# A change to a kernel

A Trainium2 kernel in raw Bass. Each change is traced through the code before it is run; then its result is given, and at the end why.

## The inputs

The reference program's inputs, by name, type and shape:

~~~text
L0_attn_x: float32 [4, 1024, 256]
L0_attn_w_q: float32 [256, 256]
L0_attn_w_k: float32 [256, 64]
L0_attn_w_v: float32 [256, 64]
L0_attn_w_o: float32 [256, 256]
L0_attn_attn_norm_w: float32 [256]
L0_attn_moe_norm_w: float32 [256]
L0_attn_gate_w: float32 [256, 8]
L0_attn_w1: float32 [8, 256, 128]
L0_attn_w3: float32 [8, 256, 128]
L0_attn_w2: float32 [8, 128, 256]
L0_ffn_gate_w: float32 [704, 256]
L0_ffn_up_w: float32 [704, 256]
L0_ffn_down_w: float32 [256, 704]
L0_ffn_gate_s: float32 [704]
L0_ffn_up_s: float32 [704]
L0_ffn_down_s: float32 [256]
~~~

## The kernel

This version passes the check below. Parts that the changes do not touch are left out, as marked.

~~~python
from contextlib import ExitStack
import numpy as np
import concourse.bass as bass
from concourse import mybir
P = 128
F32 = mybir.dt.float32
F32R = mybir.dt.float32r
BF16 = mybir.dt.bfloat16
ALU = mybir.AluOpType
ACT = mybir.ActivationFunctionType
AX_X = mybir.AxisListType.X
B, L, D = 4, 1024, 256
NH, NKV, HD = 16, 4, 16
NE, INTER = 8, 128
FI = 704
EPS = 1e-5
SCALE = HD ** -0.5
ROPE_BASE = 10000.0
TILES = L // P
CH = 512
CHUNKS = L // CH
CT = CH // P
KD = D // P
FM = -(-FI // P)
FIP = FM * P
GH = NH // NKV
QK = (NH + NKV) * HD
QKV = QK + NKV * HD
NEG = -1e30
TERMS = [(0, 0), (0, 1), (1, 0), (1, 1), (0, 2), (2, 0)]
SROWS = len(TERMS) * HD
MROWS = 3
QH = NH // 2
VW = 32
def smax_units(c):
    units = []
    for qt in range(c * CT, (c + 1) * CT):
        for k0 in range(0, (qt + 1) * P, CH):
            kn = min(CH, (qt + 1) * P - k0)
            n = min(GH, CH // kn)
            units += [(qt, list(range(j, j + n)), k0, kn) for j in range(0, GH, n)]
    return units
GROUPS = [(g, c) for c in range(CHUNKS) for g in range(NKV)]
def turn_of(g, c):
    return c * NKV + g
def attention_plan():
    todo, due = [], []
    for g, c in GROUPS:
        for u in range(len(smax_units(c))):
            todo.append(("max", g, c, u))
            due = [(n - 1, s) for n, s in due]
            todo += [s for n, s in due if n == 0]
            due = [(n, s) for n, s in due if n]
        due.append((MROW_BEHIND, ("mrow", g, c)))
    last_row = due[-1][1]
    plan, todo = todo[:LEAD], todo[LEAD:]
    steps = [(g, c, kt) for g, c in GROUPS for kt in range((c + 1) * CT)]
    cost = [(300 + CH - max(0, kt - c * CT) * P) if (g, c, kt) <= LAST_MAX or c == 0 or g < LAST_MAX[0] else 0
            for g, c, kt in steps]
    total, spent = sum(cost), 0
    for (g, c, kt), w in zip(steps, cost):
        before = GROUPS[turn_of(g, c) - 1] if (g, c) != (0, 0) else None
        plan.append(("score", g, c, kt))
        if kt:
            plan.append(("value", g, c, kt - 1))
        elif before:
            plan.append(("value", *before, (before[1] + 1) * CT - 1))
        if kt == 2 and before:
            plan.append(("turn", *before))
        plan += BESIDE_SCORES.get((g, c, kt), [])
        plan += todo[len(todo) * spent // total:len(todo) * (spent + w) // total]
        spent += w
        if (g, c, kt) == LAST_ROW:
            plan.append(last_row)
    plan.append(("value", NKV - 1, CHUNKS - 1, CHUNKS * CT - 1))
    plan.append(("turn", NKV - 1, CHUNKS - 1))
    return plan
LEAD = 41
MROW_BEHIND = 4
LAST_MAX = (NKV - 2, 1, 4)
LAST_ROW = (NKV - 2, 1, 5)
SLOTS = 5
NORM_JOBS = 4
BESIDE_SCORES = {
    (0, 1, 3): [("ao", 0, 0)], (0, 1, 4): [("ao_lo", 0, 0)], (0, 1, 5): [("ao", 0, 1)], (0, 1, 6): [("ao_lo", 0, 1)],
    (0, 1, 7): [("wo", 0, 0), ("resx", 0, 0)],
    (1, 1, 0): [("res", 0, 0)], (1, 1, 1): [("stt", 0, 0)], (1, 1, 3): [("wo", 0, 1), ("resx", 0, 1)],
    (1, 1, 4): [("res", 0, 1)], (1, 1, 5): [("stt", 0, 1)], (1, 1, 6): [("r2", 0)], (1, 1, 7): [("hm", 0, 0)],
    (2, 1, 0): [("hm", 0, 1)], (2, 1, 3): [("hmt", 0, 0)], (2, 1, 4): [("hmt_lo", 0, 0)], (2, 1, 5): [("hmt", 0, 1)],
    (2, 1, 6): [("hmt_lo", 0, 1)], (2, 1, 7): [("lg", 0)],
    (3, 1, 3): [("lt", 0), ("route", 0, 0)], (3, 1, 4): [("route", 0, 1)], (3, 1, 5): [("e", 0), ("route", 0, 2)],
    (3, 1, 6): [("route", 0, 3)], (3, 1, 7): [("ct", 0), ("ct_out", 0)],
}
BESIDE_EXPERTS = {
# ... lines 95 to 105 left out
EARLY_FROM, EARLY = 6, 6
def early_steps(plan, j):
    lead = [s for s in plan if s[0] != "score"][:next(n for n, s in enumerate(plan) if s[0] == "score")]
    part = lead[EARLY * (j - EARLY_FROM):EARLY * (j - EARLY_FROM + 1)] if j >= EARLY_FROM else []
    return part[:2], part[2:]
def micro_steps(steps):
    main, side, out = [], [], []
    for s in steps:
        if s[0] == "score":
            main += [s + (0,), s + (1,)]
        elif s[0] == "value":
            main.append(s)
        else:
            side.append(s)
    for n, s in enumerate(main):
        out += [s] + side[len(side) * n // len(main):len(side) * (n + 1) // len(main)]
    return out if main else side
def segments(plan):
    cuts = [n for n, s in enumerate(plan) if s[0] == "score"] + [len(plan)]
    return [plan[:cuts[0]]] + [plan[a:b] for a, b in zip(cuts, cuts[1:])]
class Count:
    def __init__(self, sem, per, base=0):
        self.sem, self.per, self.base = sem, per, base
    def at(self, b, k):
        return b * self.per + (k + self.base)
def build(nc, x, w_q, w_k, w_v, w_o, attn_w, moe_w, gate_w, w1, w3, w2,
          fg_w, fu_w, fd_w, fg_s, fu_s, fd_s, cos2, sin2, out):
    plan = attention_plan()
    units = [smax_units(c) for c in range(CHUNKS)]
    order = {}
    for step in plan:
        order[step] = sum(1 for s in order if s[0] == step[0])
    N_MAX, N_STEP = sum(1 for s in plan if s[0] == "max"), sum(1 for s in plan if s[0] == "score")
    N_HALF = NKV * CHUNKS
    spare = {s: n for n, s in enumerate(s for s in plan if s[0] in ("max", "mrow", "turn"))}
    N_SPARE = len(spare)
# ... lines 142 to 144 left out
    def bank_of(s):
        return 1 if s == last_turn else spare[s] % 2
    ctx = ExitStack()
    with ctx:
        def sb(name, shape, dt):
            return ctx.enter_context(nc.sbuf_tensor(name, shape, dt))
        def sem(name):
            return ctx.enter_context(nc.semaphore(name))
        def count(name, per, base=0):
            return Count(sem(name), per, base)
        def pair(name, shape):
            return [sb(name + "_hi", shape, F32R), sb(name + "_lo", shape, F32R)]
# ... lines 157 to 189 left out
        gsil = sb("gsil", [P, TILES, D], F32)
        vt = sb("vt", [P, TILES, NKV, VW], F32)
        mxa = sb("mxa", [P, 2, GH, TILES], F32)
        mxb = sb("mxb", [P, 2, GH, CT], F32)
# ... lines 194 to 204 left out
        def shared(*stages):
            made, sizes = [], []
            for stage in stages:
                with ExitStack() as here:
                    got, size = [], 0
                    for name, shape, dt in stage:
                        got.append(here.enter_context(nc.sbuf_tensor(name, shape, dt)))
                        size += int(np.prod(shape[1:])) * (2 if dt == BF16 else 4)
                made.append(got)
                sizes.append(size)
            ctx.enter_context(nc.sbuf_tensor("hold_" + stages[0][0][0], [P, max(sizes)], mybir.dt.uint8))
            return made
        ((stage_w,), (qs, ks), (aoT_hi, aoT_lo, hm, x1, lgT, sgm)) = shared(
            [("stage_w", [P, SLOTS, 2048], F32)],
            [("qs", [P, CHUNKS, NH, CH], BF16), ("ks", [P, NKV, L], BF16)],
            [("aoT_hi", [P, KD, CH], F32R), ("aoT_lo", [P, KD, CH], F32R),
             ("hm", [P, CT, D], F32), ("x1", [P, TILES, D], F32), ("lgT", [NE, CHUNKS, CH], F32), ("sgm", [P, 2, CH], F32)])
        ((pexp,), (xn, sgf, hd_hi, hd_lo), (_, gu_hi, gu_lo)) = shared(
            [("pexp", [P, 4, 2, CH], F32)],
            [("xn", [P, CT, D], F32), ("sgf", [P, 2, CH], F32),
             ("hd_hi", [P, 2, CH], F32R), ("hd_lo", [P, 2, CH], F32R)],
            [("below_gu", [P, CT, D], F32), ("gu_hi", [P, 3, CH], F32R), ("gu_lo", [P, 3, CH], F32R)])
        ((qkT,), (hmT_hi, hmT_lo)) = shared(
            [("qkT", [P, 9, L], BF16)],
            [("hmT_hi", [P, KD, L], F32R), ("hmT_lo", [P, KD, L], F32R)])
        ((ao, ot), (qk, ra, rb, rr)) = shared(
            [("ao", [P, TILES, D], F32), ("ot", [P, 2, CH], F32)],
            [("qk", [P, 4, QK], F32), ("ra", [P, 2, QK], F32), ("rb", [P, 2, QK], F32),
             ("rr", [P, 2, 3, P], F32)])
        low_row = sgf[0:1, 0, 0:P]
        gsT = gsil[:, :, :].rearrange("p t d -> p (t d)").rearrange("p (k l) -> p k l", k=KD)
        aoT, gu, hd, hmT = [aoT_hi, aoT_lo], [gu_hi, gu_lo], [hd_hi, hd_lo], [hmT_hi, hmT_lo]
        ps_spare = ctx.enter_context(nc.psum_tensor("ps_spare", [P, 2, 512], F32))
        ps_main = ctx.enter_context(nc.psum_tensor("ps_main", [P, 4, 512], F32))
        ps_acc = ctx.enter_context(nc.psum_tensor("ps_acc", [P, 2, 512], F32))
        w_in = [sem(f"w_in{i}") for i in range(SLOTS)]
        norm_in = sem("norm_in")
        x_second = [sem(f"x_second{i}") for i in range(4)]
        small_in = sem("small_in")
        ffn_low_max = sem("ffn_low_max")
        low_max_in = sem("low_max_in")
        low_flag = sem("low_flag")
        w_hi_done = sem("w_hi_done")
# ... lines 248 to 267 left out
        parts_out = count("parts_out", TILES)
        stack_in = [[count(f"stack_in{a}{c}", 16 * len(TERMS) * (2 - a)) for c in range(CHUNKS)] for a in range(2)]
        fg_ps = count("fg_ps", CHUNKS * FM)
        fu_ps = count("fu_ps", CHUNKS * FM)
# ... lines 272 to 285 left out
        exp_done = count("exp_done", 2 * N_STEP)
        N_DIAG = NKV * CHUNKS * CT
        tri_done = count("tri_done", 2 * N_DIAG)
        pv_done = count("pv_done", N_STEP)
# ... lines 290 to 309 left out
        N_EX = CHUNKS * NE
# ... lines 311 to 325 left out
        DCHAIN, PCHAIN = DCHAIN_PER, PCHAIN_PER
        x_v = x.rearrange("b (t p) d -> b p t d", p=P)
        out_v = out.rearrange("b (t p) d -> b p t d", p=P)
        staged = [
            ("wqkv", wqkv, KD * QKV, "norm_a"),
            ("fgate", fgate, KD * FIP, None),
            ("fup", fup, KD * FIP, None),
            ("fdown", fdown, FM * D, None),
            ("wo", wo, KD * D, None),
            ("wgate", wgate, KD * NE, "norm_m"),
            ("wg1", wg1, KD * NE * INTER, "norm_m"),
            ("wu3", wu3, KD * NE * INTER, "norm_m"),
            ("wd2", wd2, NE * D, None),
        ]
        LOADS = {"wqkv": 3, "fgate": 1, "fup": 1, "fdown": 2, "wo": 1, "wgate": 1,
                 "wg1": KD, "wu3": KD, "wd2": 1}
        SLOT_OF = {name: n % SLOTS for n, (name, *_) in enumerate(staged)}
        def landed(name):
            n = [s[0] for s in staged].index(name)
            return 16 * sum(LOADS[staged[m][0]] for m in range(n % SLOTS, n + 1, SLOTS))
        def flat(t):
            return t[:, :, :].rearrange("p a b -> p (a b)") if len(t.shape) == 3 else \
                t[:, :, :, :].rearrange("p a b c -> p (a b c)")
        def turned(half, src):
            views = []
            for k in range(KD):
                i, o = src[:, k * QKV:(k + 1) * QKV], half[:, k, :]
                for a in range(2):
                    c = slice(a * P, (a + 1) * P)
                    views.append((o[:, c].rearrange("p (r h) -> p r h", r=HD), i[:, c].rearrange("p (h r) -> p r h", r=HD), k))
                c = slice(NH * HD, QK)
                views.append((o[:, c].rearrange("p (r h) -> p r h", r=HD), i[:, c].rearrange("p (h r) -> p r h", r=HD), k))
                views.append((o[:, QK:QKV], i[:, QK:QKV], k))
            return views
        def split_views(name, half, src):
            if name == "wqkv":
                return [(o, i, norm_a[:, k:k + 1]) for o, i, k in turned(half, src)]
            if name in ("wgate", "wg1", "wu3"):
                n = src.shape[1] // KD
                return [(flat(half)[:, k * n:(k + 1) * n], src[:, k * n:(k + 1) * n], norm_m[:, k:k + 1])
                        for k in range(KD)]
            return [(flat(half), src, None)]
        def blocks(t):
            return (t[:, 0:NH * HD].rearrange("p (a r h) -> p a r h", a=2, r=HD),
                    t[:, NH * HD:QK].rearrange("p (a r h) -> p a r h", a=1, r=HD))
        def gate_bank(c, u):
            return ps_main[:, 2 + u, :] if c else ps_spare[:, 1, :]
        def side(kind, c, n=0):
            if c:
                return ps_spare[:, 1, :]
            if kind in ("lt", "ct"):
                return ps_spare[:, 0, :]
            return ps_acc[:, {"ao": 1, "wo": 1 - n, "hmt": 1, "lg": 1}[kind], :]
        def wait_apart(eng, sem, value):
            if not isinstance(value, int):
                value = eng.to_reg(value)
                eng.wait_ge(consts, 1)
            eng.wait_ge(sem, value)
        block = ctx.enter_context(nc.Block())
        @block.sync
        def _(sp):
            for i in range(4):
                sp.dma_start(xr[:, i, :], x_v[0, :, i, :]).then_inc(x_in[i].sem, 16)
            sp.dma_start(norm_a[:, :], attn_w.rearrange("(k p) -> p k", p=P),
# ... lines 390 to 392 left out
            def second_chunk():
                for i in range(4):
                    sp.dma_start(gsil[:, i, :], x_v[0, :, 4 + i, :]).then_inc(x_second[i], 16)
            def small():
                sp.dma_start(cos_t[:, :, :], cos2.rearrange("(t p) n -> p t n", p=P)).then_inc(small_in, 16)
                sp.dma_start(down_s[:, :], fd_s.rearrange("(k p) -> p k", p=P),
                             allow_slow_non_contiguous=True).then_inc(small_in, 16)
                sp.dma_start(sin_t[:, :, :], sin2.rearrange("(t p) n -> p t n", p=P)).then_inc(small_in, 16)
                for t, s in ((scale_g, fg_s), (scale_u, fu_s)):
                    sp.dma_start(t[:, 0:FM - 1], s[0:(FM - 1) * P].rearrange("(m p) -> p m", p=P),
                                 allow_slow_non_contiguous=True).then_inc(small_in, 16)
                    n = FI - (FM - 1) * P
                    sp.dma_start(t[0:n, FM - 1:FM], s[(FM - 1) * P:FI].rearrange("(m p) -> p m", m=1),
                                 allow_slow_non_contiguous=True).then_inc(small_in, 16)
# ... lines 407 to 457 left out
            def body(b, last):
# ... lines 459 to 463 left out
                for c in range(CHUNKS):
                    wait_apart(sp, parts_out.sem, parts_out.at(b, (c + 1) * CT))
                    for a in range(2):
                        for t, (qp, kp) in enumerate(TERMS):
                            r, x = slice(t * HD, (t + 1) * HD), slice(c * CH, (c + 1) * CH)
                            if a == 0:
                                sp.dma_start(ks[r, :, x], qkT[P - NKV * HD:P, 3 * kp + 2, x])\
                                    .then_inc(stack_in[a][c].sem, 16)
                            sp.dma_start(qs[r, c, a * QH:(a + 1) * QH, :], qkT[:, 3 * qp + a, x])\
                                .then_inc(stack_in[a][c].sem, 16)
                for s in plan:
                    if s[0] == "mrow":
# ... lines 476 to 493 left out
        def _(pool):
            def stage(name, k):
                return stage_w[:, SLOT_OF[name], 0:k * (FIP if k == KD else D)].rearrange("p (k n) -> p k n", k=k)
# ... lines 497 to 502 left out
            def link(ins):
                n[0] += 1
                ins.then_inc(pchain0, 1)
                pool.wait_ge(pchain0, n[0])
# ... lines 507 to 510 left out
            def factors(b, c, link):
                t = slice(c * CT, (c + 1) * CT)
                wait_apart(pool, st_done.sem, st_done.at(b, c + 1))
                link(nc.gpsimd.tensor_scalar(ptmp[:, 0:CT], mv[:, t, 1], EPS, None, ALU.add))
                link(nc.gpsimd.tensor_tensor(rstd[:, t], ptmp[:, 0:CT], half_neg[:, 0:CT], ALU.pow))
                link(nc.gpsimd.tensor_tensor(nmr[:, t], mv[:, t, 0], rstd[:, t], ALU.mult))
                nc.gpsimd.tensor_scalar(nmr[:, t], nmr[:, t], -1.0, None, ALU.mult).then_inc(rstd_done.sem, 1)
                link(nc.gpsimd.tensor_tensor(ptmp[:, 4:8], rstd[:, t], rstd[:, t], ALU.mult))
                link(nc.gpsimd.tensor_tensor(ptmp[:, 4:8], ptmp[:, 4:8], mv[:, t, 1], ALU.mult))
                link(nc.gpsimd.tensor_scalar(ptmp[:, 4:8], ptmp[:, 4:8], EPS, None, ALU.add))
                nc.gpsimd.tensor_tensor(ratt[:, t], ptmp[:, 4:8], half_neg[:, 0:CT], ALU.pow)\
                    .then_inc(ratt_done.sem, 1)
# ... lines 523 to 540 left out
            def body(b):
                k = [0]
                def link(ins):
                    k[0] += 1
                    ins.then_inc(pchain, 1)
                    wait_apart(pool, pchain, b * PCHAIN + k[0])
                def rope(i):
                    pool.wait_ge(qkv_out.sem, qkv_out.at(b, i + 1))
                    if i >= 2:
                        pool.wait_ge(rope_done.sem, rope_done.at(b, i - 1))
                    cos = cos_t[:, i, :].rearrange("p (a r h) -> p a r h", a=1, h=1)
                    for o, s in zip(blocks(ra[:, i % 2, :]), blocks(qk[:, i % 4, :])):
                        last = nc.gpsimd.tensor_tensor(o, s, cos.to_broadcast(list(o.shape)), ALU.mult)
                    last.then_inc(ra_done.sem, 1)
                def pool_side(steps):
                    for kind, *at in steps:
                        if kind == "r2":
                            c, = at
                            pool.wait_ge(st2_done.sem, st2_done.at(b, c + 1))
                            link(nc.gpsimd.tensor_tensor(ptmp2[:, c, :], mv2[:, c, :, 0], mv2[:, c, :, 0], ALU.mult))
                            link(nc.gpsimd.tensor_tensor(ptmp2[:, c, :], ptmp2[:, c, :], mv2[:, c, :, 1], ALU.add))
                            link(nc.gpsimd.tensor_scalar(ptmp2[:, c, :], ptmp2[:, c, :], EPS, None, ALU.add))
                            nc.gpsimd.tensor_tensor(r2[:, c, :], ptmp2[:, c, :], half_neg[:, 0:CT], ALU.pow)\
                                .then_inc(r2_done.sem, 1)
                        elif kind == "stats":
                            factors(b, at[0], link)
                def ones_below_k():
                    pool.wait_ge(w_lo_done, len(staged))
                    pool.wait_ge(flo_done.sem, flo_done.at(b, TILES))
                    pool.wait_ge(ra_done.sem, ra_done.at(b, TILES))
                    nc.gpsimd.memset(ks[SROWS:SROWS + MROWS, :, :], 1.0).then_inc(ones_done, 1)
                    pool.wait_ge(ones_done, 1)
                rope(0)
                rope(1)
                for j in range(CHUNKS * FM):
                    for i in (2 * j + 2, 2 * j + 3):
                        if i < TILES:
                            rope(i)
                    if b == 0 and j == TILES:
                        ones_below_k()
                    pool.wait_ge(fhi_done.sem, fhi_done.at(b, j + 1))
                    if j >= 2:
                        pool.wait_ge(fd_ps.sem, fd_ps.at(b, j - 1))
                    nc.gpsimd.tensor_tensor(hd_lo[:, j % 2, :], sgf[:, j % 2, :], hd_hi[:, j % 2, :].bitcast(F32),
                                            ALU.subtract).then_inc(flo_done.sem, 1)
                for s in late:
                    pool_side([s])
                    if s[0] == "score" and s[3] >= s[2] * CT:
                        for pr in range(2):
                            n = 2 * order[s] + pr
                            wait_apart(pool, exp_done.sem, exp_done.at(b, n + 1))
                            v = pexp[:, n % 4, :, 0:P]
                            nc.gpsimd.affine_select(out=v, in_=v, compare_op=ALU.is_ge, fill=0.0, base=0,
                                                    pattern=[[0, 2], [1, P]], channel_multiplier=-1)\
                                .then_inc(tri_done.sem, 1)
                for n in range(N_EX):
                    pool_side(BESIDE_EXPERTS.get((n, "a"), []))
                    pool.wait_ge(mhi_done.sem, mhi_done.at(b, n + 1))
                    if n >= 3:
                        pool.wait_ge(md_ps.sem, md_ps.at(b, n - 2))
                    nc.gpsimd.tensor_tensor(gu_lo[:, n % 3, :], sgm[:, n % 2, :], gu_hi[:, n % 3, :].bitcast(F32),
                                            ALU.subtract).then_inc(mlo_done.sem, 1)
                    pool_side(BESIDE_EXPERTS.get((n, "b"), []))
                assert k[0] == PCHAIN, k[0]
            for b in range(B):
                body(b)
        @block.scalar
        def _(act):
            def take_norm(b, q, bank):
                c, k = divmod(q, KD)
                act.wait_ge(xt_ps.sem, xt_ps.at(b, q + 1))
                nc.scalar.activation(xnT[0][:, k, c * CH:(c + 1) * CH], ps_spare[:, bank, :], ACT.Copy)\
                    .then_inc(xhi_done.sem, 1)
            def high(n):
                name, halves, cols, _ = staged[n]
                act.wait_ge(w_in[n % SLOTS], landed(name))
                for o, i, factor in split_views(name, halves[0], stage_w[:, n % SLOTS, 0:cols]):
                    last = nc.scalar.activation(o, i, ACT.Copy, scale=1.0 if factor is None else factor)
                last.then_inc(w_hi_done, 1)
            act.wait_ge(norm_in, 16 * 2)
# ... lines 621 to 630 left out
            def preload(n, function):
                nc.scalar.activation(unread[:, n:n + 1], half_neg[:, 0:1], function)
            def body(b):
                def take_qkv(i):
                    act.wait_ge(qkv_ps.sem, qkv_ps.at(b, i + 1))
                    if i >= 4:
                        act.wait_ge(parts_ps.sem, parts_ps.at(b, i - 3))
                    if i == 0:
                        act.wait_ge(ratt_done.sem, ratt_done.at(b, 0))
                    nc.scalar.activation(qk[:, i % 4, :], ps_spare[:, 0, 0:QK], ACT.Copy, scale=ratt[:, i:i + 1])
                    nc.scalar.activation(vt[:, i, :, 0:HD],
                                         ps_spare[:, 0, QK:QKV].rearrange("p (h e) -> p h e", e=HD),
                                         ACT.Copy, scale=ratt[:, i:i + 1]).then_inc(qkv_out.sem, 1)
                def part_hi(i):
                    act.wait_ge(parts_ps.sem, parts_ps.at(b, i + 1))
                    nc.scalar.activation(qkT[:, 0:3, i * P:(i + 1) * P],
                                         ps_spare[:, 1, 0:3 * P].rearrange("p (a t) -> p a t", a=3), ACT.Copy)\
                        .then_inc(phi_done.sem, 1)
                def part_mid(i):
                    act.wait_ge(pr_done.sem, pr_done.at(b, i + 1))
                    nc.scalar.activation(qkT[:, 3:6, i * P:(i + 1) * P], rr[:, i % 2, :, :], ACT.Copy)\
                        .then_inc(pmid_done.sem, 1)
                def ffn_tail(c):
                    act.wait_ge(fd_ps.sem, fd_ps.at(b, (c + 1) * FM))
                    if c == 0:
                        wait_apart(act, fin_done.sem, fin_done.at(b, 0))
                    for k in range(KD):
                        last = nc.scalar.activation(gsT[:, k, c * CH:(c + 1) * CH], ps_acc[:, k, :], ACT.Silu,
                                                    scale=down_s[:, k:k + 1])
                    last.then_inc(gsil_done.sem, 1)
# ... lines 661 to 663 left out
                for j in range(CHUNKS * FM):
# ... lines 665 to 674 left out
                    if j >= 2:
                        act.wait_ge(flo_done.sem, flo_done.at(b, j - 1))
                    nc.scalar.activation(sgf[:, j % 2, :], ps_main[:, j % 2, :], ACT.Silu, scale=scale_g[:, m:m + 1])\
                        .then_inc(fsil_done.sem, 1)
                    if 1 <= j <= TILES // 2:
# ... lines 680 to 688 left out
                ffn_tail(CHUNKS - 1)
                preload(1, ACT.Exp)
                def act_side(steps):
                    for kind, *at in steps:
# ... lines 693 to 709 left out
                        elif kind == "e":
                            c, = at
                            act.wait_ge(d_done.sem, d_done.at(b, c + 1))
                            nc.scalar.activation(rs[:, 5, :], rs[:, 4, :], ACT.Exp).then_inc(e_done.sem, 1)
                        elif kind == "ct_out":
                            c, = at
                            act.wait_ge(ct_ps.sem, ct_ps.at(b, c + 1))
                            nc.scalar.activation(cT[0:3 * NE, c, :],
                                                 side("ct", c)[0:3 * NE, :].bitcast(BF16)[:, 0:CH], ACT.Copy)\
                                .then_inc(ct_done.sem, 1)
                        elif kind == "xt":
                            take_norm(b, at[0], 1)
                for s in late:
                    act_side([s])
                    if s[0] == "score":
                        _, g, c, kt = s
                        q0 = max(0, kt - c * CT) * P
                        w = CH - q0
                        for pr in range(2):
                            n = 2 * order[s] + pr
                            act.wait_ge(st_ps.sem, st_ps.at(b, n + 1))
                            if order[s] >= 2:
                                act.wait_ge(pv_done.sem, pv_done.at(b, order[s] - 1))
                            nc.scalar.activation(pexp[:, n % 4, :, 0:w], ps_main[:, 2 * pr:2 * pr + 2, 0:w], ACT.Exp,
                                                 scale=SCALE).then_inc(exp_done.sem, 1)
                    if s[0] == "value" and s[3] == (s[2] + 1) * CT - 1:
                        _, g, c, kt = s
                        h = turn_of(g, c)
                        act.wait_ge(pv_done.sem, pv_done.at(b, order[s] + 1))
                        if h >= 2:
                            act.wait_ge(max_ps.sem, max_ps.at(b, spare[("turn", *GROUPS[h - 2])] + 1))
                        nc.scalar.activation(ot[:, h % 2, :], ps_acc[:, h % 2, :], ACT.Copy).then_inc(ot_done.sem, 1)
                for n in range(N_EX):
                    act.wait_ge(mg_ps.sem, mg_ps.at(b, n + 1))
                    if n >= 2:
                        act.wait_ge(mlo_done.sem, mlo_done.at(b, n - 1))
                    nc.scalar.activation(sgm[:, n % 2, :], ps_main[:, n % 2, :], ACT.Silu).then_inc(msil_done.sem, 1)
                    act_side(BESIDE_EXPERTS.get((n, "a"), []))
                    act.wait_ge(mh_done.sem, mh_done.at(b, n + 1))
                    if n >= 3:
                        act.wait_ge(md_ps.sem, md_ps.at(b, n - 2))
                    nc.scalar.activation(gu_hi[:, n % 3, :], sgm[:, n % 2, :], ACT.Copy).then_inc(mhi_done.sem, 1)
# ... lines 752 to 755 left out
        def _(dve):
            def stats(c, src, got, link):
                for t in range(CT):
                    got(c * CT + t)
                    last = nc.vector.bn_stats(st6[:, t, :], src[:, t, :])
                link(last, wait_apart)
                for t in range(CT):
                    last = nc.vector.bn_aggr(mv[:, c * CT + t, :], st6[:, t, :])
                last.then_inc(st_done.sem, 1)
            def normalise(b, c, src=xr):
                dve.wait_ge(rstd_done.sem, rstd_done.at(b, c + 1))
                if c:
                    dve.wait_ge(xt_ps.sem, xt_ps.at(b, KD))
                for t in range(CT):
                    i = c * CT + t
                    nc.vector.tensor_scalar(xn[:, t, :], src[:, t, :], rstd[:, i:i + 1], nmr[:, i:i + 1],
                                            ALU.mult, ALU.add).then_inc(x_used.sem, 1)
            def norm_low(b, q, bank):
                c, k = divmod(q, KD)
                t = slice(c * CH, (c + 1) * CH)
                dve.wait_ge(xhi_done.sem, xhi_done.at(b, q + 1))
                nc.vector.tensor_tensor(xnT[1][:, k, t], ps_spare[:, bank, :], xnT[0][:, k, t].bitcast(F32),
                                        ALU.subtract).then_inc(xlo_done.sem, 1)
            linked = [0]
            def link(ins, wait):
                linked[0] += 1
                ins.then_inc(dchain0, 1)
                wait(dve, dchain0, linked[0])
            def low(n):
                name, halves, cols, _ = staged[n]
                src = stage_w[:, n % SLOTS, 0:cols]
                dve.wait_ge(w_hi_done, n + 1)
                for (o, i, factor), (hi, _, _) in zip(split_views(name, halves[1], src), split_views(name, halves[0], src)):
                    if factor is None:
                        last = nc.vector.tensor_tensor(o, i, hi.bitcast(F32), ALU.subtract)
                    else:
                        last = nc.vector.scalar_tensor_tensor(out=o, in0=i, scalar=factor, in1=hi.bitcast(F32),
                                                              op0=ALU.mult, op1=ALU.subtract)
                last.then_inc(w_lo_done, 1)
            def first_x(t):
                dve.wait_ge(x_in[t].sem if t < 4 else x_second[t - 4], 16)
# ... lines 797 to 823 left out
            def body(b):
                k = [0]
                def link(ins, wait=None):
                    k[0] += 1
                    ins.then_inc(dchain, 1)
                    if wait:
                        wait(dve, dchain, b * DCHAIN + k[0])
                    else:
                        dve.wait_ge(dchain, b * DCHAIN + k[0])
                def got_x(n):
                    dve.wait_ge(x_in[n % 4].sem, x_in[n % 4].at(b, 16 * (n // 4 + 1)))
# ... lines 835 to 853 left out
                def part_rest(i):
                    dve.wait_ge(phi_done.sem, phi_done.at(b, i + 1))
                    if i >= 2:
                        dve.wait_ge(parts_out.sem, parts_out.at(b, i - 1))
                    nc.vector.tensor_tensor(rr[:, i % 2, :, :], ps_spare[:, 1, 0:3 * P].rearrange("p (a t) -> p a t", a=3),
                                            qkT[:, 0:3, i * P:(i + 1) * P], ALU.subtract).then_inc(pr_done.sem, 1)
                def part_low(i):
                    dve.wait_ge(pmid_done.sem, pmid_done.at(b, i + 1))
                    t = slice(i * P, (i + 1) * P)
                    nc.vector.tensor_tensor(qkT[:, 6:9, t], rr[:, i % 2, :, :], qkT[:, 3:6, t], ALU.subtract)\
                        .then_inc(parts_out.sem, 1)
# ... lines 865 to 931 left out
                def wide(v):
                    return v.rearrange("p (t a) -> p t a", a=1).to_broadcast([P, CT, NE])
# ... lines 934 to 970 left out
                def add_moe(c):
                    dve.wait_ge(md_ps.sem, md_ps.at(b, (c + 1) * NE))
                    for u in range(2):
                        i = c * CT + 2 * u
                        v = x1[:, i:i + 2, :].rearrange("p t d -> p (t d)")
                        last = nc.vector.tensor_tensor(v, v, ps_acc[:, u, :], ALU.add)
                    last.then_inc(moe_added.sem, 1)
                def finish(c, u):
                    i = c * CT + 2 * u
                    v = x1[:, i:i + 2, :].rearrange("p t d -> p (t d)")
                    dve.wait_ge(moe_added.sem, moe_added.at(b, c + 1))
                    dve.wait_ge(gt_ps.sem, gt_ps.at(b, 2 * c + u + 1))
                    nc.vector.tensor_tensor(v, v, gate_bank(c, u), ALU.mult).then_inc(gmul_done.sem, 1)
                    dve.wait_ge(gmul_done.sem, gmul_done.at(b, 2 * c + u + 1))
                    n = 2 * TILES + i
                    got_x(n)
                    got_x(n + 1)
                    nc.vector.tensor_tensor(v, v, xr[:, n % 4:n % 4 + 2, :].rearrange("p t d -> p (t d)"), ALU.add)\
                        .then_inc(fin_done.sem, 1)
# ... lines 990 to 1035 left out
                def residual_x(c, u):
                    i = c * CT + 2 * u
                    for n in (i, i + 1):
                        got_x(n)
                        nc.vector.tensor_scalar(x1[:, n, :], xr[:, n % 4, :], rstd[:, n:n + 1], nmr[:, n:n + 1],
                                                ALU.mult, ALU.add).then_inc(x_used.sem, 1)
                def residual(c, u):
                    i = c * CT + 2 * u
                    dve.wait_ge(x_used.sem, x_used.at(b, i + 2))
                    dve.wait_ge(wo_ps.sem, wo_ps.at(b, 2 * c + u + 1))
                    v = x1[:, i:i + 2, :].rearrange("p t d -> p (t d)")
                    nc.vector.tensor_tensor(v, v, side("wo", c, u), ALU.add).then_inc(x1_done.sem, 1)
                def residual_stats(c, u):
                    i = c * CT + 2 * u
                    dve.wait_ge(x1_done.sem, x1_done.at(b, 2 * c + u + 1))
                    nc.vector.bn_stats(st6[:, 2 * u, :], x1[:, i, :])
                    last = nc.vector.bn_stats(st6[:, 2 * u + 1, :], x1[:, i + 1, :])
                    if u:
                        link(last, wait_apart)
                        for t in range(CT):
                            last = nc.vector.bn_aggr(mv2[:, c, t, :], st6[:, t, :])
                        last.then_inc(st2_done.sem, 1)
# ... lines 1058 to 1079 left out
        def _(pe):
            def three(out_ap, a, bb, a_sel, b_sel, ks, first=True, last=True, without=None):
                passes = {None: ((0, 0), (0, 1), (1, 0)), "a": ((0, 0), (0, 1)), "b": ((0, 0), (1, 0))}[without]
                todo = [(k, x, y) for k in ks for x, y in passes]
                for n, (k, x, y) in enumerate(todo):
                    ins = nc.tensor.matmul(out_ap, a_sel(a[x], k), b_sel(bb[y], k), start=first and n == 0,
                                           stop=last and n == len(todo) - 1, skip_group_check=True)
                return ins
            def turn_norm(b, q, bank):
                c, k = divmod(q, KD)
                pe.wait_ge(x_used.sem, x_used.at(b, TILES + (c + 1) * CT))
                for t in range(CT):
                    last = nc.tensor.transpose(ps_spare[:, bank, t * P:(t + 1) * P], xn[:, t, k * P:(k + 1) * P],
                                               ident[:, :])
                last.then_inc(xt_ps.sem, 1)
# ... lines 1095 to 1101 left out
            def body(b, whole):
                def project(i):
                    if i == 0:
                        pe.wait_ge(xlo_done.sem, xlo_done.at(b, 0))
                    else:
                        pe.wait_ge(qkv_out.sem, qkv_out.at(b, i))
                    three(ps_spare[:, 0, 0:QKV], xnT, wqkv, lambda t, k: t[:, k, i * P:(i + 1) * P],
                          lambda t, k: t[:, k, :], range(KD)).then_inc(qkv_ps.sem, 1)
                def turn_parts(i):
                    pe.wait_ge(rope_done.sem, rope_done.at(b, i + 1))
                    if i:
                        pe.wait_ge(pr_done.sem, pr_done.at(b, i))
                    for n, at in enumerate((0, P, QK - P)):
                        last = nc.tensor.transpose(ps_spare[:, 1, n * P:(n + 1) * P], qk[:, i % 4, at:at + P],
                                                   ident[:, :])
                    last.then_inc(parts_ps.sem, 1)
                loaded = set()
                def bank_free(s):
                    n = spare[s]
                    if n == 0:
                        pe.wait_ge(pr_done.sem, pr_done.at(b, TILES))
                    elif n >= 2:
                        pe.wait_ge(max_used.sem, max_used.at(b, n - 1))
                def spare_step(s):
                    if s[0] == "max":
                        _, g, c, u = s
                        if (g * GH // QH, c) not in loaded:
                            loaded.add((g * GH // QH, c))
                            here = stack_in[g * GH // QH][c]
                            pe.wait_ge(here.sem, here.at(b, here.per))
                        qt, heads, k0, kn = units[c][u]
                        bank_free(s)
# ... lines 1134 to 1161 left out
                def pe_side(steps):
                    for kind, *at in steps:
                        if kind == "ao":
                            c, k = at
                            if k == 0:
                                pe.wait_ge(w_lo_done, len(staged))
                                pe.wait_ge(max_used.sem, max_used.at(b, spare[("turn", NKV - 1, c)] + 1))
                            else:
                                pe.wait_ge(aolo_done.sem, aolo_done.at(b, c * KD + k))
# ... lines 1171 to 1261 left out
                for j in range(CHUNKS * FM):
# ... lines 1263 to 1267 left out
                    three(ps_main[:, j % 2, :], fgate, xnT, w_of, x_of, range(KD),
                          without="a" if whole else None).then_inc(fg_ps.sem, 1)
                    if 1 <= j <= TILES // 2:
                        turn_parts(2 * j - 2)
# ... lines 1272 to 1277 left out
                    elif j >= 2:
                        pe.wait_ge(fh_done.sem, fh_done.at(b, j - 1))
                    three(ps_main[:, 2 + j % 2, :], fup, xnT, w_of, x_of, range(KD),
                          without="a" if whole else None).then_inc(fu_ps.sem, 1)
                    if 1 <= j <= TILES // 2:
                        turn_parts(2 * j - 1)
# ... lines 1284 to 1288 left out
                for s in [m for seg in segments(late) for m in micro_steps(seg)]:
                    if s[0] == "score":
                        _, g, c, kt, pr = s
                        q0 = max(c * CH, kt * P)
                        w = (c + 1) * CH - q0
                        n = 2 * order[s[:4]] + pr
                        if n == 0:
                            pe.wait_ge(ones_done, 1)
                        if kt == 0 and pr == 0:
                            h = turn_of(g, c)
                            pe.wait_ge(mrow_in[h % 2].sem, mrow_in[h % 2].at(b, 16 * (h // 2 + 1)))
# ... lines 1300 to 1303 left out
                        for j in range(2):
                            ins = nc.tensor.matmul(ps_main[:, 2 * pr + j, 0:w],
                                                   ks[0:SROWS + MROWS, g, kt * P:(kt + 1) * P],
                                                   qs[0:SROWS + MROWS, c, g * GH + 2 * pr + j, CH - w:CH],
                                                   start=True, stop=True)
                        ins.then_inc(st_ps.sem, 1)
                    elif s[0] == "value":
                        _, g, c, kt = s
                        n = order[("score", g, c, kt)]
                        h = turn_of(g, c)
                        q0 = max(0, kt - c * CT) * P
                        if kt >= c * CT:
                            pe.wait_ge(tri_done.sem, tri_done.at(b, 2 * (h * CT + kt - c * CT) + 2))
                        else:
                            pe.wait_ge(exp_done.sem, exp_done.at(b, 2 * n + 2))
                        if kt == 0:
                            if h >= 2:
                                pe.wait_ge(ot_done.sem, ot_done.at(b, h - 1))
                            if (g, c) == (1, 1):
                                pe.wait_ge(x1_done.sem, x1_done.at(b, 1))
                            elif (g, c) == (2, 1):
                                pe.wait_ge(x1_done.sem, x1_done.at(b, 2))
                            elif (g, c) == (3, 1):
                                pe.wait_ge(lg_out.sem, lg_out.at(b, 1))
                            elif h == 0:
                                pe.wait_ge(gsil_done.sem, gsil_done.at(b, CHUNKS))
                        for j in range(GH):
                            ins = nc.tensor.matmul(ps_acc[j * VW:(j + 1) * VW, h % 2, q0:CH], vt[:, kt, g, :],
                                                   pexp[:, (2 * n + j // 2) % 4, j % 2, 0:CH - q0],
                                                   start=(kt == 0), stop=(kt == (c + 1) * CT - 1),
                                                   skip_group_check=True)
                        ins.then_inc(pv_done.sem, 1)
                    else:
                        spare_step(s)
                        pe_side([s])
                def gate(n):
                    c, e = divmod(n, NE)
                    if n == 0:
                        pe.wait_ge(w_lo_done, len(staged))
                        pe.wait_ge(exp_done.sem, exp_done.at(b, 2 * N_STEP))
                    elif n >= 2:
                        pe.wait_ge(msil_done.sem, msil_done.at(b, n - 1))
                    if e == 0:
                        pe.wait_ge(hmlo_done.sem, hmlo_done.at(b, (c + 1) * KD))
                    three(ps_main[:, n % 2, :], wg1, hmT, lambda a, k: a[:, k, e, :],
                          lambda a, k: a[:, k, c * CH:(c + 1) * CH], range(KD)).then_inc(mg_ps.sem, 1)
                def up(n):
                    c, e = divmod(n, NE)
                    if n >= 2:
                        pe.wait_ge(mu_used.sem, mu_used.at(b, n - 1))
                    three(ps_main[:, 2 + n % 2, :], wu3, hmT, lambda a, k: a[:, k, e, :],
                          lambda a, k: a[:, k, c * CH:(c + 1) * CH], range(KD)).then_inc(mu_ps.sem, 1)
                def weights(n):
                    c, e = divmod(n, NE)
                    if e == 0:
                        pe.wait_ge(ct_done.sem, ct_done.at(b, c + 1))
                    if n:
                        pe.wait_ge(mh_done.sem, mh_done.at(b, n))
                    nc.tensor.matmul(ps_spare[:, 0, :], pick[:, e, :], cT[:, c, :], start=True, stop=True)\
                        .then_inc(wb_ps.sem, 1)
                def down2(n):
                    c, e = divmod(n, NE)
                    pe.wait_ge(mlo_done.sem, mlo_done.at(b, n + 1))
                    if n == 0:
                        pe.wait_ge(ot_done.sem, ot_done.at(b, N_HALF))
                    elif e == 0:
                        pe.wait_ge(moe_added.sem, moe_added.at(b, c))
                    for t in range(CT):
                        ins = three(ps_acc[:, t // 2, t % 2 * D:(t % 2 + 1) * D], gu, wd2,
                                    lambda a, k: a[:, n % 3, t * P:(t + 1) * P], lambda a, k: a[:, e, :], [0],
                                    first=(e == 0 and t % 2 == 0), last=(e == NE - 1))
                    ins.then_inc(md_ps.sem, 1)
# ... lines 1376 to 1401 left out
DCHAIN_PER = 78
PCHAIN_PER = 18
_INS = ['L0_attn_x', 'L0_attn_w_q', 'L0_attn_w_k', 'L0_attn_w_v', 'L0_attn_w_o', 'L0_attn_attn_norm_w',
        'L0_attn_moe_norm_w', 'L0_attn_gate_w', 'L0_attn_w1', 'L0_attn_w3', 'L0_attn_w2', 'L0_ffn_gate_w',
        'L0_ffn_up_w', 'L0_ffn_down_w', 'L0_ffn_gate_s', 'L0_ffn_up_s', 'L0_ffn_down_s']
_TURNED = ('L0_ffn_gate_w', 'L0_ffn_up_w', 'L0_ffn_down_w')
def rope_tables():
    half = HD // 2
    inv = (np.float32(1.0) / np.float32(ROPE_BASE) ** (np.arange(half, dtype=np.float32) / np.float32(half)))
    ang = np.arange(L, dtype=np.float32)[:, None] * inv.astype(np.float32)[None, :]
    c, s = np.cos(ang).astype(np.float32), np.sin(ang).astype(np.float32)
    return np.repeat(c, 2, axis=1), np.stack([-s, s], axis=-1).reshape(L, HD)
def kernel(**inputs):
# ... lines 1415 to 1420 left out
    for name in _INS:
# ... lines 1422 to 1424 left out
        args.append(nc.dram_tensor(f"in_{name}_dram", a.shape, _mybir.dt.from_np(a.dtype), kind="ExternalInput").ap())
    for name, a in zip(("cos", "sin"), rope_tables()):
        arrays[f"in_{name}_dram"] = a
        args.append(nc.dram_tensor(f"in_{name}_dram", a.shape, _mybir.dt.from_np(a.dtype), kind="ExternalInput").ap())
    out = nc.dram_tensor("out_0_dram", (B, L, D), _mybir.dt.float32, kind="ExternalOutput").ap()
# ... lines 1430 to 1433 left out
~~~

## The check

Each version is built for the chip and then run in the instruction-level simulator with its race detector on. The run must end, and the outputs must be finite and agree with the reference within bounds. A version can fail by a data race, a semaphore race, a deadlock, NaN or inf, wrong values, a read of memory that it has not written, or a refusal by the build. The simulator fills memory that was never written with NaN and refuses most reads of bytes that still belong to an earlier tile.

## Change 1, to the kernel above

~~~diff
--- before.py
+++ after.py
@@ -61,10 +61,10 @@
     for (g, c, kt), w in zip(steps, cost):
         before = GROUPS[turn_of(g, c) - 1] if (g, c) != (0, 0) else None
         plan.append(("score", g, c, kt))
-        if kt:
-            plan.append(("value", g, c, kt - 1))
-        elif before:
-            plan.append(("value", *before, (before[1] + 1) * CT - 1))
+        if kt % 2 == 0:
+            last = (g, c, kt) if kt else (*before, (before[1] + 1) * CT) if before else None
+            if last:
+                plan += [("value", *last[:2], last[2] - 2), ("value", *last[:2], last[2] - 1)]
         if kt == 2 and before:
             plan.append(("turn", *before))
         plan += BESIDE_SCORES.get((g, c, kt), [])
@@ -72,7 +72,7 @@
         spent += w
         if (g, c, kt) == LAST_ROW:
             plan.append(last_row)
-    plan.append(("value", NKV - 1, CHUNKS - 1, CHUNKS * CT - 1))
+    plan += [("value", NKV - 1, CHUNKS - 1, CHUNKS * CT - n) for n in (2, 1)]
     plan.append(("turn", NKV - 1, CHUNKS - 1))
     return plan
 LEAD = 41
@@ -224,9 +224,10 @@
             [("xn", [P, CT, D], F32), ("sgf", [P, 2, CH], F32),
              ("hd_hi", [P, 2, CH], F32R), ("hd_lo", [P, 2, CH], F32R)],
             [("below_gu", [P, CT, D], F32), ("gu_hi", [P, 3, CH], F32R), ("gu_lo", [P, 3, CH], F32R)])
-        ((qkT,), (hmT_hi, hmT_lo)) = shared(
+        ((qkT,), (hmT_hi, hmT_lo), (pexp_more,)) = shared(
             [("qkT", [P, 9, L], BF16)],
-            [("hmT_hi", [P, KD, L], F32R), ("hmT_lo", [P, KD, L], F32R)])
+            [("hmT_hi", [P, KD, L], F32R), ("hmT_lo", [P, KD, L], F32R)],
+            [("pexp_more", [P, 2, KD, CHUNKS, CH], F32)])
         ((ao, ot), (qk, ra, rb, rr)) = shared(
             [("ao", [P, TILES, D], F32), ("ot", [P, 2, CH], F32)],
             [("qk", [P, 4, QK], F32), ("ra", [P, 2, QK], F32), ("rb", [P, 2, QK], F32),
@@ -368,6 +369,9 @@
         def blocks(t):
             return (t[:, 0:NH * HD].rearrange("p (a r h) -> p a r h", a=2, r=HD),
                     t[:, NH * HD:QK].rearrange("p (a r h) -> p a r h", a=1, r=HD))
+        def exps(n):
+            n %= 6
+            return pexp[:, n, :, :] if n < 4 else pexp_more[:, n - 4, :, CHUNKS - 1, :]
         def gate_bank(c, u):
             return ps_main[:, 2 + u, :] if c else ps_spare[:, 1, :]
         def side(kind, c, n=0):
@@ -589,7 +593,7 @@
                         for pr in range(2):
                             n = 2 * order[s] + pr
                             wait_apart(pool, exp_done.sem, exp_done.at(b, n + 1))
-                            v = pexp[:, n % 4, :, 0:P]
+                            v = exps(n)[:, :, 0:P]
                             nc.gpsimd.affine_select(out=v, in_=v, compare_op=ALU.is_ge, fill=0.0, base=0,
                                                     pattern=[[0, 2], [1, P]], channel_multiplier=-1)\
                                 .then_inc(tri_done.sem, 1)
@@ -728,9 +732,9 @@
                         for pr in range(2):
                             n = 2 * order[s] + pr
                             act.wait_ge(st_ps.sem, st_ps.at(b, n + 1))
-                            if order[s] >= 2:
-                                act.wait_ge(pv_done.sem, pv_done.at(b, order[s] - 1))
-                            nc.scalar.activation(pexp[:, n % 4, :, 0:w], ps_main[:, 2 * pr:2 * pr + 2, 0:w], ACT.Exp,
+                            if order[s] >= 3:
+                                act.wait_ge(pv_done.sem, pv_done.at(b, order[s] - 2))
+                            nc.scalar.activation(exps(n)[:, :, 0:w], ps_main[:, 2 * pr:2 * pr + 2, 0:w], ACT.Exp,
                                                  scale=SCALE).then_inc(exp_done.sem, 1)
                     if s[0] == "value" and s[3] == (s[2] + 1) * CT - 1:
                         _, g, c, kt = s
@@ -1329,7 +1333,7 @@
                                 pe.wait_ge(gsil_done.sem, gsil_done.at(b, CHUNKS))
                         for j in range(GH):
                             ins = nc.tensor.matmul(ps_acc[j * VW:(j + 1) * VW, h % 2, q0:CH], vt[:, kt, g, :],
-                                                   pexp[:, (2 * n + j // 2) % 4, j % 2, 0:CH - q0],
+                                                   exps(2 * n + j // 2)[:, j % 2, 0:CH - q0],
                                                    start=(kt == 0), stop=(kt == (c + 1) * CT - 1),
                                                    skip_group_check=True)
                         ins.then_inc(pv_done.sem, 1)
~~~

### Trace

1. The diff, hunk by hunk.
- `attention_plan` loop: values move from one per score to two after each even `kt`; `pv_done` order and `ps_acc` timing are touched.
- Plan tail: the last two values follow the last score.
- `shared`: a third overlay `pexp_more` [P,2,KD,CHUNKS,CH] F32 on the bytes of `qkT` and `hmT`.
- `exps(n)`: a ring of six pairs, slots 4 and 5 in `pexp_more[:, n-4, :, 1, :]`.
- Pool `affine_select`: operand taken from `exps(n)`.
- ACT `Exp`: the `pv_done` wait loosens from order-1 to order-2, starting at order 3; the output is `exps(n)`.
- PE value matmul: the moving operand comes from `exps`.

2. Plan order. For group (0,0): score 0, score 1, score 2, values 0 and 1, score 3. Then (1,0): score 4, values 2 and 3, score 5, score 6, values 4 and 5. Last: score 30 (3,1,6), values 28 and 29, score 31, values 30 and 31. Every value appears once, in score order, so `order` of a value still equals `order` of its score, and `pv_done` at order+1 still means what `exp_done` at 2n+2 expects.

3. Does the looser wait protect six slots? Exp of order 3 uses n=6,7, slots 0 and 1, last used by order 0. It waits for `order[s] - 1 - 1 = 1`, so value 0 is done. Order 31 waits for 29, so value 28, the user of the same slots (28 = 31-3), is done. The wait is exact.

4. Can that wait deadlock? Exp 3 needs value 0, issued after score 2. Exp 4 needs value 1, also after score 2. Exp 5 needs value 2, issued after score 4, and value 2 needs only exp 2 and its Pool mask. Exp 31 needs value 28, issued after score 30. None needs a value behind a score that awaits that exp. The lines 1300 to 1303 in the score step are left out; a reuse wait there on the exp one step earlier would fit this order.

5. `ps_acc` and the beside steps. The first value of (1,1) now comes after score (1,1,2), later than before, with its wait on `x1_done` at 1; `stt` and `res` need only earlier steps. Last values of a group still follow the next group's score 0, and `("turn", *before)` still follows at `kt == 2`. For (0,1,3) `ao` uses bank 1 after the turn of (3,0), whose `max_used` it awaits. Nothing here reorders two users of a bank.

6. Bytes of the overlay. `qkT` is 9*1024*2 = 18432 bytes per partition, `hmT` pair 16384, `pexp_more` 2*2*2*512*4 = 16384, so the hold does not grow. `pexp_more[0,0,1]` is bytes 2048-4095, `[0,1,1]` 6144-8191, `[1,0,1]` 10240-12287, `[1,1,1]` 14336-16383. Those are columns 512 to 1023 of `hmT_hi` k=0,1 and `hmT_lo` k=0,1: the chunk 1 half. The beside steps write `hmT` for chunk 0 only during attention (`("hmt", 0, k)`), so bytes are disjoint from that. Chunk 1 of `hmT` depends on the turned attention output, hence on the last values.

7. The same bytes as `qkT`: a plane is 2048 bytes, so the four ranges are planes 1, 3, 5 and 7. Who still reads these? The sync engine's stacking DMAs: `sp.dma_start(qs[r, c, a * QH:(a + 1) * QH, :], qkT[:, 3 * qp + a, x])`. For a=1 they read planes 1, 4 and 7; for a=0 planes 0, 3, 6 and, as keys, 2, 5, 8. Chunk 0 is the first 1024 bytes of a plane, chunk 1 the second 1024. What orders their end before an exp?

8. The waits on `stack_in[a][c]` printed are in `spare_step`, at the first "max" of each (a, c). A c=0 group has 1+2+4+4 = 11 units. The lead of 41 holds 38 maxes and 3 mrows, so it reaches (3,0) and covers (0,0) and (1,0), not chunk 1.

9. When are the chunk 1 waits met? A c=1 group has 5+6+8+8 = 27 units; todo is 152+7-41 = 118. The cost total is 4*2480 + 2*5728 + 5*812 = 25436. Index 6 of todo is max (0,1,0). After score (0,0,1) spent is 1496 and 118*1496//25436 = 6; after (0,0,2) it is 2052, giving 9. So `stack_in[0][1]` is awaited beside order 2. The first max of (2,1) is index 6+54+2 = 62, which needs spent of about 13580: 9920 after chunk 0, 13168 after (0,1,3), 13980 after (0,1,4). So `stack_in[1][1]` is awaited only beside order 20.

10. First trip into the new slots: order 2, (0,0,2), n=4,5. `q0` is 256, `w` 256, 1024 bytes: bytes 2048-3071 and the like, chunk 0 of planes 1, 3, 5, 7. The lead awaited both a for chunk 0 before the score matmul, and exp follows `st_ps`. This trip is ordered.

11. Second trip: order 5 is (1,0,1), n=10,11. `q0` is 128, `w` 384, 1536 bytes: 2048-3583 in plane 1 and 14336-15871 in plane 7. That covers columns 512 to 767 of these planes, chunk 1. The readers are the a=1, c=1 DMAs with qp=0 and qp=2. Exp 5 waits on `st_ps` and on `pv_done` at 3. PE has by then met `stack_in[0][0]`, `[1][0]` and `[0][1]`, which clears planes 3 and 5, but not `[1][1]`. Order 8, (2,0,0), writes the full 2048 bytes likewise.

12. Does anything else close it? `mrow_in` is awaited before order 4, from DMAs that sync issues after the stack DMAs. The Trainium skill states that two DMAs on one queue are not ordered in completion, and that only the full semaphore count shows the data has landed. So a later DMA's count does not show that `stack_in[1][1]` DMAs finished reading. The mrow lines 476 to 493 and part of `spare_step` are left out; the printed lines give no such wait, and the `loaded` set places the wait at the first (2,1) max.

13. Remaining operands: `affine_select` on SBUF by Pool, a 4-byte SBUF exp output, and an F32 moving operand as before; all shapes match [P,2,CH]. Value reads 0:CH-q0, exactly what exp wrote, so no unwritten bytes.

14. Weighing. The ring, the plan and the `hmT` overlap close. The ACT write of order 5 into planes 1 and 7 of `qkT` has no printed ordering with the a=1, chunk 1 stacking DMAs; the old code first wrote these bytes only with `hmT`, beside (2,1,3), after that wait. The forecast is a data race in the first batch, with a small chance that an unseen line orders it.

Verdict before the run: it fails with a data race (chance of passing: 13 in 100).

### Result

The version failed with a data race.

~~~text
RaceCondition: Single-core race (core 0)
WRITE(pexp_more) without proper synchronization with prior op READ(qkT) that updates stack_in11 to 80, but this WRITE only waited on stack_in11 >= 0. The prior op is SDMA packets on HWDGE queue of SP (qSPDynamicHW) engines 0,1,2,3,4,5,6,7,8,9,10,11,12,13,14,15 (#70 on engine 0).
Prior Instruction I-141 :  SP DMACopy out=[dt.bfloat16@qs_set+1060864:[[16384, 16], [512, 8], [1, 512]]] in=[dt.bfloat16@qkT_set+1536:[[9216, 128], [1, 1], [1, 512]]] queue=qSPDynamicHW mode=Copy oob_is_err=True cce_op=AluOpType.bypass single_packet=False ant_dge_precooked=False  update:S[stack_in11]+=16
Current Instruction I-1973 : ACT Activation wait:S[pv_done]>=3 out=[dt.float32@pexp_more_set+512:[[4096, 128], [1024, 2], [1, 384]]] in=[dt.float32@ps_main_set:[[2048, 128], [512, 2], [1, 384]], 0, 0.25, 0] func=ActivationFunctionType.Exp  update:S[exp_done]++1
~~~

## Trying a fix

Step 11 found it: I-141 is the a=1, c=1 query read of plane 1, bringing `stack_in11` to 80; I-1973, order 5, waits on `pv_done` 3 only. ACT must await all 96 before `n == 10`; the other query terms and order 8 are then covered too.

~~~diff
--- before.py
+++ after.py
@@ -733,4 +733,7 @@
                             n = 2 * order[s] + pr
                             act.wait_ge(st_ps.sem, st_ps.at(b, n + 1))
+                            if n == 10:
+                                here = stack_in[1][1]
+                                act.wait_ge(here.sem, here.at(b, here.per))
                             if order[s] >= 3:
                                 act.wait_ge(pv_done.sem, pv_done.at(b, order[s] - 2))
~~~

The full count of each batch shows that all six a=1, c=1 reads have ended; later exps and the Pool masks follow. `stack_in[0][1]` is already met by PE before score 5. Sync issues these DMAs before any mrow step and needs only `parts_out`, so the added wait closes no cycle. What remains is an unseen user of the overlay or an unseen reuse wait on PE, which the early stop may have hidden. Chance of passing: 86 in 100.

The patched version passed the check.

The patched version passes, so the wait suffices for the checker; it was not run on a chip. It cures the fault, keeps ring and plan, and gives up only the overlap of order 5 with unfinished a=1, chunk 1 reads. "`pv_done` 3 only" is false of the code: ACT also waits on `st_ps`. "needs only `parts_out`" guesses at left-out lines 459 to 463. The same wait could stand at `n == 4`.

## Why change 1 failed

The exp of order 5 wrote bytes of plane 1 that an a=1, chunk 1 stacking DMA reads, and neither ACT nor a wait that it inherits from PE had awaited `stack_in[1][1]`. By the Trainium skill, a DMA's full semaphore count shows that its data has landed, so that its source has been read too. Before the change the exps wrote `pexp` alone, which shares no bytes with `qkT`, so ACT needed no such wait.

On a chip the harm is not settled. The skill says that within one queue of one engine a later descriptor's completion shows that earlier ones there have finished reading. The mrow DMA awaited before order 4 might give that, but its engine count is not printed; not run.

The trace in hindsight. Steps 7 to 11 decided it and hold. The message confirms plane 1; plane 7 was not named.
Step 2 is false in "Last: score 30 (3,1,6), values 28 and 29, score 31, values 30 and 31": there are 16 + 32 = 48 scores, so (3,1,6) is order 46, followed by values 44 and 45, score 47, and values 46 and 47. The verdict does not rest on it.
Step 12 goes too far in "does not show that `stack_in[1][1]` DMAs finished reading": within one ring a later write comes after an earlier read, so what leaves it open is whether the mrow DMA uses every engine of those reads, which the left-out lines hide.
Step 14 is false in "first wrote these bytes only with `hmT`, beside (2,1,3)": that step writes chunk 0 columns, bytes 0 to 2047 for k=0, as step 6 implies; the chunk 1 writes are not printed.
Steps 4 and 12 lean on left-out lines. The failing run shows that none orders the pair for the checker, and the patched version ran to its end, so step 4's finding of no deadlock stands.

To carry over. When a buffer is laid over another whose last readers are DMAs, find what shows that those DMAs' reads have ended, most plainly a wait for their full count, and check that it is ordered before the first write through the new name for every part of the bytes, here also the chunk 1 half.
